# A change to a kernel

A Trainium2 kernel in raw Bass. Each change is traced through the code before it is run; then its result is given, and at the end why.

## The inputs

From the reference program:

~~~python
kernel_name = 'mk_cond_resid_d2_seqx_r2_b13ec0'
~~~

The reference program's inputs, by name, type and shape:

~~~text
x: float32 [8, 1024, 512]
cond_512: float32 [8, 256]
L0_cond_weight: float32 [512, 512]
L0_cond_bias: float32 [512]
L0_cond_affine_w: float32 [512, 256]
L0_cond_affine_b: float32 [512]
L1_cond_k_aff_w: float32 [512, 256]
L1_cond_k_aff_b: float32 [512]
L1_cond_k_w: float32 [512, 512]
L1_cond_k_b: float32 [512]
L1_cond_o_aff_w: float32 [512, 256]
L1_cond_o_aff_b: float32 [512]
L1_cond_o_w: float32 [512, 512]
L1_cond_o_b: float32 [512]
~~~

## The kernel

This version passes the check below. Parts that the changes do not touch are left out, as marked.

~~~python
from contextlib import ExitStack
import concourse.bass as bass
from concourse import mybir
F32 = mybir.dt.float32
F32R = mybir.dt.float32r
ALU = mybir.AluOpType
ACT = mybir.ActivationFunctionType
AX_X = mybir.AxisListType.X
P = 128
HEADS = 16
EPS = 1e-8
CLAMP = 256.0
DMA = 16
def build(nc, xT, condT, wT, affT, aff_b, lin_b, block_ones, token_mask, head_diag, dim_eye, outT):
    F, NT = xT.shape
    SD, B = condT.shape
    HD = F // HEADS
    KB = F // P
    SB = SD // P
    HR = P // HD
    T = 256
    N = NT // T
    PER_BATCH = NT // B // T
    TB = T // HR
    TG = P // HEADS
    NG = T // TG
    GJ = NG // HR
    NC = HEADS + HD
    SU = NG // GJ
    PB = 512 // P
    NPB = GJ // PB
    W = TB // HR
    DEPTH = 4
    NX1 = DEPTH + 1
    NLB = 3
    GAIN = (float(SD) ** -0.5, 1.0, 1.0)
    SCALE = float(HD) ** -0.5
    L0, K, O = range(3)
# ... lines 39 to 41 left out
    with ExitStack() as ctx:
        def sb(name, shape, dt=F32):
            return ctx.enter_context(nc.sbuf_tensor(name, [P] + shape, dt))
        def ps(name, shape):
            return ctx.enter_context(nc.psum_tensor(name, [P] + shape, F32))
        def sem(name):
            return ctx.enter_context(nc.semaphore(name))
# ... lines 49 to 66 left out
        x1_hi, x1_lo = sb("x1_hi", [KB, T], F32R), sb("x1_lo", [KB, T], F32R)
        kx_sb = sb("kx", [2, KB, T])
        k_rhs = sb("k_rhs", [1 + HD // HEADS, TB, HEADS])
        k_bd = sb("k_bd", [TB, HR, HEADS])
        sv_sb = sb("sv", [2, NG, NC])
        mx = sb("mx", [NG])
        mx_hi, mx_lo = sb("mx_hi", [NG], F32R), sb("mx_lo", [NG], F32R)
        md_hi, md_lo = sb("md_hi", [NG, HEADS], F32R), sb("md_lo", [NG, HEADS], F32R)
        ex = sb("ex", [NG, HEADS])
        ex_hi, ex_lo = sb("ex_hi", [NG, HEADS], F32R), sb("ex_lo", [NG, HEADS], F32R)
        rcp = sb("rcp", [NG, HEADS])
        err = sb("err", [NG, HEADS])
        prob = sb("prob", [NG, HEADS])
        p_bd = sb("p_bd", [NG, TG, HEADS])
        y_sb = sb("y", [HEADS, HR, W])
        yr_sb = sb("yr", [KB, T])
        y_hi, y_lo = sb("y_hi", [2, KB, T], F32R), sb("y_lo", [2, KB, T], F32R)
        o_sb = sb("o", [2, KB, T])
        def halves(t, a, b, n=2):
            names = [f"d{d}" for d in range(len(t.shape) - 1)]
            flat = t.rearrange(f"p {' '.join(names)} -> p ({' '.join(names)})")
            return [flat[:, h * a * b:(h + 1) * a * b].rearrange("p (a b) -> p a b", a=a) for h in range(n)]
# ... lines 89 to 96 left out
        ld_first, ld_small = sem("ld_first"), sem("ld_small")
        ld_x = [sem(f"ld_x{i}") for i in range(2)]
        ld_kbd = sem("ld_kbd")
        st_o = [sem(f"st_o{i}") for i in range(2)]
        g_eps, g_zero = sem("g_eps"), sem("g_zero")
        v_eye = sem("v_eye")
        pe_style, v_style = sem("pe_style"), sem("v_style")
# ... lines 104 to 106 left out
        pe_lin, a_lin = sem("pe_lin"), sem("a_lin")
        a_xhi, v_xlo = sem("a_xhi"), sem("v_xlo")
        v_clip, v_x1 = sem("v_clip"), sem("v_x1")
        a_x1hi, v_x1lo = sem("a_x1hi"), sem("v_x1lo")
        a_krhs, v_krhs = sem("a_krhs"), sem("v_krhs")
        pe_s, a_sv = sem("pe_s"), sem("a_sv")
        v_max, v_mhi, v_mlo, v_diag = sem("v_max"), sem("v_mhi"), sem("v_mlo"), sem("v_diag")
        pe_c, v_sub, a_exp = sem("pe_c"), sem("v_sub"), sem("a_exp")
        v_ehi, v_elo, pe_d = sem("v_ehi"), sem("v_elo"), sem("pe_d")
        a_ln, a_rcp, v_err, v_rcp = sem("a_ln"), sem("a_rcp"), sem("v_err"), sem("v_rcp")
        v_prob, v_pbd, a_pbd = sem("v_prob"), sem("v_pbd"), sem("a_pbd")
        pe_pv, a_y, v_yr, a_yr = sem("pe_pv"), sem("a_y"), sem("v_yr"), sem("a_yr")
        a_yhi, v_ylo = sem("a_yhi"), sem("v_ylo")
        v_out = sem("v_out")
        def blocks(l, c, ms=range(KB)):
            return [("lin", l, c, m) for m in ms]
        def score_units(c, js=range(SU)):
            return [("scores", c, j) for j in js]
        def one(step, c):
            return [(step, c)]
        def norms_of(l, ms):
            return [("norms", l, m) for m in ms]
        last = N - 1
        def pe_steps(i):
            return (blocks(L0, i, [0, 1]) + one("max", i - 2) + blocks(L0, i, [2, 3])
                    + blocks(O, i - 4, [0, 1]) + one("sum", i - 2) + blocks(O, i - 4, [2, 3])
                    + blocks(K, i) + score_units(i - 1) + one("pv", i - 2))
        SHARED_K = (0, 1, 2, last)
        SHARED_Y, SHARED_P = N - 3, N - 2
        def k_moved(c):
            shared = len([s for s in SHARED_K if s <= c])
            return 2 * HR * (c + 1) - HR * shared, HR * shared
        pe_program = (
            one("styles", L0) + blocks(L0, 0, [0, 1]) + norms_of(L0, [0]) + blocks(L0, 0, [2])
            + norms_of(L0, [1, 2, 3]) + one("styles", K) + blocks(L0, 0, [3]) + norms_of(K, [0, 1])
# ... lines 142 to 162 left out
                block_no[step[1:]] = len(block_no)
        def done(l, c, m):
            return block_no[(l, c, m)] + 1
        def heads_to_partitions(copy, j):
            y_v = y_sb[:, :, :, :].rearrange("p h b w -> p h (b w)")
            for hr in range(HR):
                inst = copy(yr_sb[HD * hr:HD * (hr + 1), :, j * TB:(j + 1) * TB], y_v[HD * j:HD * (j + 1), hr * KB:(hr + 1) * KB, :])
            return inst
        def kx_to_block(copy, c, part):
            tb, h = part // 2, part % 2
            for hr in range(h * HR // 2, (h + 1) * HR // 2):
                inst = copy(k_rhs[HD * tb:HD * (tb + 1), 0, :, hr * KB:(hr + 1) * KB],
                            kx_sb[HD * hr:HD * (hr + 1), c % 2, :, tb * TB:(tb + 1) * TB].rearrange("p m w -> p w m"))
            return inst
        block = ctx.enter_context(nc.Block())
        @block.sync
        def _(sp):
            def load_x(c):
                if c >= 2:
                    sp.wait_ge(v_x1, 2 * (c - 1))
                sp.dma_start(x_sb[:, c % 2], xT_v[:, :, c * T:(c + 1) * T]).then_inc(ld_x[c % 2], DMA)
            def load_affine(l, landed):
                sp.dma_start(aff_v[l], affT[l].rearrange("(s p) f -> p s f", p=P)).then_inc(landed, DMA)
                sp.dma_start(affb_sb[l][:], aff_b[l]).then_inc(landed, DMA)
            def load_weights(l, h):
                ks = slice(h * KB // 2, (h + 1) * KB // 2)
                sp.dma_start(w_raw[l][:, ks], wT[l].rearrange("(k p) f -> p k f", p=P)[:, ks]).then_inc(
                    ld_w[l][h], DMA)
            def spread_k(c):
                if c == 0:
                    sp.wait_ge(g_zero, 1)
                else:
                    sp.wait_ge(pe_s, SU * c)
                for tb in range(HR):
                    by_act, by_dve = k_moved(c)
                    if c in SHARED_K and tb >= HR // 2:
                        sp.wait_ge(v_krhs, by_dve - 2 * (HR - tb - 1))
                    else:
                        sp.wait_ge(a_krhs, by_act - 2 * ((HR // 2 if c in SHARED_K else HR) - tb - 1))
                    sp.dma_start(k_bd[HD * tb:HD * (tb + 1), :, tb, :],
                                 k_rhs[HD * tb:HD * (tb + 1), 0]).then_inc(ld_kbd, DMA)
            def store(c, h, parts):
                ks = slice(h * KB // parts, (h + 1) * KB // parts)
                sp.wait_ge(v_out, 2 * c + 2 * (h + 1) // parts)
                sp.dma_start(outT_v[:, ks, c * T:(c + 1) * T], o_sb[:, c % 2, ks]).then_inc(st_o[c % 2], DMA)
# ... lines 208 to 223 left out
            for i in range(N):
                if i < 3:
                    load_x(i + 2)
                if i >= 1:
                    spread_k(i - 1)
                if 3 <= i < N - 2:
                    load_x(i + 2)
                if DEPTH <= i < last:
                    store(i - 4, 0, 1)
            spread_k(last)
            for c in range(last - DEPTH, last):
                store(c, 0, 1)
            for h in range(2):
                store(last, h, 2)
            for b in range(2):
                sp.wait_ge(st_o[b], DMA * (len(range(b, N, 2)) + (b == last % 2)))
        @block.gpsimd
        def _(pool):
            pool.memset(eps_sb[:, :], EPS).then_inc(g_eps, 1)
            for l in (K, O):
                for h in range(2):
                    pool.wait_ge(ld_w[l][h], DMA)
                pool.tensor_tensor(w_sq[l], w_raw[l], w_raw[l], ALU.mult).then_inc(g_wsq, 1)
            pool.wait_ge(pe_norm, 1)
            pool.memset(k_bd[:, :, :, :], 0.0).then_inc(g_zero, 1)
# ... lines 249 to 334 left out
            def sums_over_token(c):
                over_token(c, v_elo, ex_hi, ex_lo, pe_d)
# ... lines 337 to 341 left out
        def _(act):
            evacuated = []
            def evacuate(l, c, m, out):
                evacuated.append((l, c, m))
                assert done(l, c, m) == len(evacuated)
                act.wait_ge(pe_lin, done(l, c, m))
                b = c // PER_BATCH
                if c == 0 and m == 0:
                    act.wait_ge(v_demod, l + 1)
                src = lin_ps[:, block_no[(l, c, m)] % NLB, 0:T]
                if l == O:
                    src = src.rearrange("p (j b w) -> p j b w", j=HR, b=HR)
                act.activation(out, src, ACT.Identity, bias=bias_sb[l][:, m:m + 1],
                               scale=demod[l][:, m, b:b + 1]).then_inc(a_lin, 1)
            def hi_part(l, c, h, out, src, raised):
                b = c // PER_BATCH
                if c == 0:
                    act.wait_ge(v_style, l + 1)
                for k in range(h * KB // 2, (h + 1) * KB // 2):
                    a = act.activation(out[:, k], src[:, k], ACT.Copy, scale=style[l][:, k, b:b + 1])
                a.then_inc(raised, 1)
            def x_hi_of(c, h):
                act.wait_ge(ld_x[c % 2], DMA * (c // 2 + 1))
                if c:
                    act.wait_ge(pe_lin, done(L0, c - 1, KB - 1))
                hi_part(L0, c, h, x_hi, x_sb[:, c % 2], a_xhi)
            def weights_hi(l, h):
                ks = slice(h * KB // 2, (h + 1) * KB // 2)
                act.wait_ge(ld_w[l][h], DMA)
                act.activation(w_hi[l][:, ks], w_raw[l][:, ks], ACT.Copy).then_inc(a_whi, 1)
            def copy(out, src):
                return act.activation(out, src, ACT.Copy)
            def ones_rounded(_):
                act.activation(ones_r[:], ones_f[:], ACT.Copy).then_inc(a_ones, 1)
# ... lines 376 to 378 left out
                               ACT.Sqrt, bias=eps_sb[:, 0:1]).then_inc(a_norm, 1)
                if l == O:
                    act.preload_act_table_set("natural_log_exp_and_others")
            def copy_k(c, part):
                if part == 0:
                    act.wait_ge(a_lin, done(K, c, KB - 1))
                    if c:
                        act.wait_ge(pe_s, SU * c)
                kx_to_block(copy, c, part).then_inc(a_krhs, 1)
            act.preload_act_table_set("sqrt_and_others")
            x_hi_of(0, 0)
            weights_hi(L0, 0)
# ... lines 391 to 398 left out
            def guess_reciprocal(c):
                act.wait_ge(pe_d, c + 1)
                act.activation(rcp[:], cd_ps[:, :].rearrange("p (g h) -> p g h", h=HEADS), ACT.Ln).then_inc(a_ln, 1)
                act.wait_ge(a_ln, c + 1)
                act.activation(rcp[:], rcp[:], ACT.Exp, scale=-1.0).then_inc(a_rcp, 1)
            def x1_hi_of(c, h):
                if c and h == 0:
                    act.wait_ge(pe_lin, done(K, c - 1, KB - 1))
                act.wait_ge(v_x1, 2 * c + h + 1)
                hi_part(K, c, h, x1_hi, x1_sb[:, c % NX1], a_x1hi)
            def y_hi_of(c, h):
                act.wait_ge(v_yr, c + 1)
                if c >= SHARED_Y:
                    act.wait_ge(a_yr, c - SHARED_Y + 1)
                if c >= 2:
                    act.wait_ge(pe_lin, done(O, c - 2, KB - 1))
                hi_part(O, c, h, y_hi[:, c % 2], yr_sb, a_yhi)
# ... lines 416 to 424 left out
                               ACT.Copy).then_inc(a_sv, 1)
            def evacuate_y(c, k):
                if c and k == 0:
                    act.wait_ge(v_yr, c)
                    if c > SHARED_Y:
                        act.wait_ge(a_yr, c - SHARED_Y)
                act.wait_ge(pe_pv, NPB * c + k + 1)
                act.activation(y_sb[:, :, :, k * 2 * PB:(k + 1) * 2 * PB].rearrange("p h b w -> p w b h"),
                               y_ps[:, k, :].rearrange("p (w b h) -> p w b h", b=HR, h=HEADS),
                               ACT.Copy).then_inc(a_y, 1)
            def exponentials(c):
                act.wait_ge(v_sub, c + 1)
                act.activation(ex[:], ex[:], ACT.Exp, scale=SCALE).then_inc(a_exp, 1)
            def spread_some(c):
                act.wait_ge(v_prob, c + 1)
                act.wait_ge(pe_pv, NPB * c)
                for t in range(TG // 2, TG):
                    a = act.activation(p_bd[:, :, t, :], prob[:], ACT.Copy, scale=tok_mask[:, t:t + 1])
                a.then_inc(a_pbd, 1)
            def copy_some_y(c):
                act.wait_ge(a_y, NPB * (c + 1))
                act.wait_ge(a_yhi, 2 * c)
                act.wait_ge(v_ylo, 2 * c)
                for j in range(HR // 2, HR):
                    a = heads_to_partitions(copy, j)
                a.then_inc(a_yr, 1)
            def l0_out(c, m):
                if m == 0 and c >= NX1:
                    act.wait_ge(v_out, 2 * (c - DEPTH))
                if m == 0 and c in (1, 3):
                    act.wait_ge(pe_norm, 2 if c == 1 else 3)
                evacuate(L0, c, m, x1_sb[:, c % NX1, m])
            def k_out(c, m):
                if m == 0 and c >= 2:
                    act.wait_ge(a_krhs, k_moved(c - 2)[0])
                    act.wait_ge(v_krhs, k_moved(c - 2)[1])
                evacuate(K, c, m, kx_sb[:, c % 2, m])
            def o_out(c, m):
                if m == 0 and c >= 2:
                    act.wait_ge(st_o[c % 2], DMA * (c // 2))
                evacuate(O, c, m, o_sb[:, c % 2, m].rearrange("p (b j w) -> p j b w", b=HR, j=HR))
            def act_steps(i):
                c0, c1, c2, c3, c4 = range(i, i - 5, -1)
                return [
                    (c0, l0_out, 0), (c1, copy_k, 2), (c1, copy_k, 3), (c0, l0_out, 1), (c1, copy_k, 4),
                    (c0, l0_out, 2), (c2, exponentials), (c0, l0_out, 3), (c1, copy_k, 5), (c0, x1_hi_of, 0),
                    (c4, o_out, 0), (c0, x1_hi_of, 1), (c4, o_out, 1), (c2, guess_reciprocal),
                    (c1, copy_k, 6), (c4, o_out, 2), (c1, copy_k, 7), (c4, o_out, 3),
                    (c0, k_out, 0), (c0, k_out, 1), (c0, k_out, 2), (c0, k_out, 3),
                    (i + 1, x_hi_of, 0), (c1, evacuate_scores, 0), (i + 1, x_hi_of, 1),
                    (c1, evacuate_scores, 1), (c3, y_hi_of, 0), (c1, evacuate_scores, 2), (c3, y_hi_of, 1),
                    (c1, evacuate_scores, 3), (c2, evacuate_y, 0), (c0, copy_k, 0), (c2, evacuate_y, 1),
                    (c0, copy_k, 1)]
            act_head = [
                (0, l0_out, 0), (0, l0_out, 1), (1, x_hi_of, 0), (1, x_hi_of, 1), (O, weights_hi, 0), (0, l0_out, 2),
                (0, x1_hi_of, 0), (0, l0_out, 3), (1, l0_out, 0), (0, ones_rounded), (K, roots), (1, l0_out, 1),
                (0, x1_hi_of, 1), (1, l0_out, 2), (1, l0_out, 3), (2, x_hi_of, 0), (O, weights_hi, 1),
                (2, x_hi_of, 1), (O, roots), (0, k_out, 0), (0, k_out, 1), (0, k_out, 2), (0, k_out, 3),
                (1, x1_hi_of, 0), (0, copy_k, 0), (0, copy_k, 1), (0, copy_k, 2), (2, l0_out, 0), (0, copy_k, 3),
                (1, x1_hi_of, 1), (2, l0_out, 1), (2, l0_out, 2), (2, l0_out, 3), (1, k_out, 0), (1, k_out, 1),
                (3, x_hi_of, 0), (2, x1_hi_of, 0), (1, k_out, 2), (0, evacuate_scores, 0), (1, k_out, 3),
                (2, x1_hi_of, 1), (0, evacuate_scores, 1), (3, x_hi_of, 1), (1, copy_k, 0), (0, evacuate_scores, 2),
                (0, evacuate_scores, 3), (1, copy_k, 1), (3, l0_out, 0), (3, l0_out, 1), (0, exponentials),
                (3, l0_out, 2), (3, l0_out, 3), (1, copy_k, 2), (1, copy_k, 3), (0, guess_reciprocal),
                (4, x_hi_of, 0), (2, k_out, 0), (2, k_out, 1), (4, x_hi_of, 1), (1, evacuate_scores, 0),
                (1, evacuate_scores, 1), (3, x1_hi_of, 0), (2, k_out, 2), (2, k_out, 3), (3, x1_hi_of, 1),
                (1, evacuate_scores, 2), (1, evacuate_scores, 3), (2, copy_k, 0), (2, copy_k, 1), (3, k_out, 0),
                (0, evacuate_y, 0), (0, evacuate_y, 1), (2, copy_k, 2), (3, k_out, 1), (2, copy_k, 3),
                (1, exponentials), (3, k_out, 2), (4, l0_out, 0), (4, l0_out, 1), (1, guess_reciprocal),
                (2, evacuate_scores, 0), (3, k_out, 3), (2, evacuate_scores, 1), (2, evacuate_scores, 2),
                (0, y_hi_of, 0), (0, y_hi_of, 1), (2, evacuate_scores, 3), (4, l0_out, 2), (3, copy_k, 0),
                (3, copy_k, 1), (4, x1_hi_of, 0), (1, evacuate_y, 0), (1, evacuate_y, 1), (3, copy_k, 2),
                (4, l0_out, 3), (3, copy_k, 3), (2, exponentials), (3, copy_k, 4), (3, copy_k, 5), (4, x1_hi_of, 1),
                (0, o_out, 0), (0, o_out, 1), (0, o_out, 2), (3, copy_k, 6), (2, guess_reciprocal), (0, o_out, 3),
                (3, copy_k, 7), (5, x_hi_of, 0), (4, k_out, 0), (1, y_hi_of, 0), (4, k_out, 1),
                (3, evacuate_scores, 0), (3, evacuate_scores, 1), (3, evacuate_scores, 2), (1, y_hi_of, 1),
                (5, x_hi_of, 1), (3, evacuate_scores, 3), (4, k_out, 2), (4, k_out, 3), (4, copy_k, 0),
                (4, copy_k, 1), (2, evacuate_y, 0), (2, evacuate_y, 1)]
            act_tail = [
                (last - 1, copy_k, 2), (last - 1, copy_k, 3), (last - 2, exponentials), (last, l0_out, 0),
                (last - 1, copy_k, 4), (last - 1, copy_k, 5), (last, l0_out, 1), (last, l0_out, 2),
                (last, l0_out, 3), (last, x1_hi_of, 0), (last, x1_hi_of, 1), (last - 4, o_out, 0),
                (last - 4, o_out, 1), (last - 1, copy_k, 6), (last - 1, copy_k, 7), (last - 2, guess_reciprocal),
                (last, k_out, 0), (last, k_out, 1), (last - 1, evacuate_scores, 0), (last, k_out, 2),
                (last - 3, y_hi_of, 0), (last - 1, evacuate_scores, 1), (last, k_out, 3), (last - 3, y_hi_of, 1),
                (last, copy_k, 0), (last - 1, evacuate_scores, 2), (last - 1, evacuate_scores, 3), (last, copy_k, 1),
                (last, copy_k, 2), (last, copy_k, 3), (last - 4, o_out, 2), (last - 2, evacuate_y, 0),
                (last - 2, evacuate_y, 1), (last - 2, copy_some_y), (last - 1, exponentials), (last - 2, y_hi_of, 0),
                (last - 4, o_out, 3), (last - 3, o_out, 0), (last, evacuate_scores, 0), (last, evacuate_scores, 1),
                (last - 1, guess_reciprocal), (last - 2, y_hi_of, 1), (last - 3, o_out, 1), (last - 3, o_out, 2),
                (last, evacuate_scores, 2), (last - 1, spread_some), (last, evacuate_scores, 3),
                (last - 3, o_out, 3), (last - 2, o_out, 0), (last - 1, evacuate_y, 0), (last - 1, evacuate_y, 1),
                (last - 1, copy_some_y), (last, exponentials), (last - 2, o_out, 1), (last - 1, y_hi_of, 0),
                (last - 1, y_hi_of, 1), (last, guess_reciprocal), (last - 2, o_out, 2), (last, spread_some),
                (last - 2, o_out, 3), (last - 1, o_out, 0), (last - 1, o_out, 1), (last, evacuate_y, 0),
                (last, evacuate_y, 1), (last, copy_some_y), (last, y_hi_of, 0), (last, y_hi_of, 1),
                (last - 1, o_out, 2), (last - 1, o_out, 3), (last, o_out, 0), (last, o_out, 1), (last, o_out, 2),
                (last, o_out, 3)]
            for c, step, *args in act_head + [s for i in range(DEPTH + 1, last) for s in act_steps(i)] + act_tail:
                step(c, *args)
        @block.vector
        def _(dve):
# ... lines 527 to 533 left out
            def x_lo_of(c, h):
                lo_part(L0, c, h, x_lo, x_sb[:, c % 2], x_hi, a_xhi, v_xlo)
            def x1_lo_of(c, h):
                lo_part(K, c, h, x1_lo, x1_sb[:, c % NX1], x1_hi, a_x1hi, v_x1lo)
            def y_lo_of(c, h):
                lo_part(O, c, h, y_lo[:, c % 2], yr_sb, y_hi[:, c % 2], a_yhi, v_ylo)
# ... lines 540 to 547 left out
            def weights_lo(l, h):
                ks = slice(h * KB // 2, (h + 1) * KB // 2)
                dve.wait_ge(a_whi, 2 * l + h + 1)
                dve.tensor_tensor(w_lo[l][:, ks], w_raw[l][:, ks], w_hi[l][:, ks], ALU.subtract).then_inc(v_wlo, 1)
            def demod_of(l):
                dve.wait_ge(a_norm, l + 1)
                dve.reciprocal(demod[l][:], norm[l][:]).then_inc(v_demod, 1)
# ... lines 555 to 564 left out
            dve.tensor_copy(
                k_rhs[:, 1:], eye[:].rearrange("p (e i) -> p e i", i=HEADS).unsqueeze(2).to_broadcast(
                    [P, HD // HEADS, TB, HEADS])).then_inc(v_eye, 1)
            def copy_y(c, h):
                if h and c >= SHARED_Y:
                    return
                dve.wait_ge(a_y, NPB * (c + 1))
                if c:
                    dve.wait_ge(a_yhi, 2 * c)
                    dve.wait_ge(v_ylo, 2 * c)
                for j in range(h * HR // 2, (h + 1) * HR // 2):
                    v = heads_to_partitions(dve.tensor_copy, j)
                if h or c >= SHARED_Y:
                    v.then_inc(v_yr, 1)
            def copy_k(c):
                dve.wait_ge(a_lin, done(K, c, KB - 1))
                if c:
                    dve.wait_ge(pe_s, SU * c)
                for part in range(HR, 2 * HR):
                    kx_to_block(dve.tensor_copy, c, part).then_inc(v_krhs, 1)
            def make_x1(c, h):
                x1h = x1_sb[:, c % NX1, h * half:(h + 1) * half]
                dve.wait_ge(a_lin, done(L0, c, (h + 1) * half - 1))
                dve.tensor_scalar(x1h, x1h, CLAMP, -CLAMP, ALU.min, ALU.max).then_inc(v_clip, 1)
                dve.wait_ge(v_clip, 2 * c + h + 1)
                dve.tensor_tensor(x1h, x1h, x_sb[:, c % 2, h * half:(h + 1) * half], ALU.add).then_inc(v_x1, 1)
# ... lines 591 to 603 left out
            def finish(c, h):
                oh = o_sb[:, c % 2, h * half:(h + 1) * half]
                dve.wait_ge(a_lin, done(O, c, (h + 1) * half - 1))
                dve.tensor_tensor(oh, oh, x1_sb[:, c % NX1, h * half:(h + 1) * half], ALU.add).then_inc(v_out, 1)
# ... lines 608 to 634 left out
            def dve_steps(i):
                c0, c1, c2, c3, c4 = range(i, i - 5, -1)
                return [
                    (c2, subtract_maxima), (c0, make_x1, 0), (c2, split_exponentials), (c0, make_x1, 1),
                    (c0, x1_lo_of, 0), (c3, copy_y, 0), (c0, x1_lo_of, 1),
                    (c2, refine_reciprocal), (c4, finish, 0), (c2, spread_probabilities), (c4, finish, 1),
                    (c3, copy_y, 1), (i + 1, x_lo_of, 0), (i + 1, x_lo_of, 1),
                    (c3, y_lo_of, 0), (c3, y_lo_of, 1), (c1, maxima)]
            dve_head = [
                (K, style_of), (0, make_x1, 0), (1, x_lo_of, 0), (1, x_lo_of, 1), (0, make_x1, 1), (O, style_of),
                (1, make_x1, 0), (0, x1_lo_of, 0), (0, x1_lo_of, 1), (K, demod_of), (O, weights_lo, 0),
                (O, demod_of), (O, weights_lo, 1), (1, make_x1, 1), (2, x_lo_of, 0), (2, x_lo_of, 1), (0, copy_k),
                (1, x1_lo_of, 0), (1, x1_lo_of, 1), (2, make_x1, 0), (3, x_lo_of, 0), (2, make_x1, 1),
                (2, x1_lo_of, 0), (2, x1_lo_of, 1), (3, x_lo_of, 1), (1, copy_k), (0, maxima), (0, subtract_maxima),
                (0, split_exponentials), (3, make_x1, 0), (0, refine_reciprocal), (0, spread_probabilities),
                (3, make_x1, 1), (3, x1_lo_of, 0), (4, x_lo_of, 0), (4, x_lo_of, 1), (3, x1_lo_of, 1), (1, maxima),
                (2, copy_k), (1, subtract_maxima), (0, copy_y, 0), (1, split_exponentials), (0, copy_y, 1),
                (4, make_x1, 0), (1, refine_reciprocal), (1, spread_probabilities), (0, y_lo_of, 0), (0, y_lo_of, 1),
                (2, maxima), (2, subtract_maxima), (4, make_x1, 1), (2, split_exponentials), (4, x1_lo_of, 0),
                (1, copy_y, 0), (4, x1_lo_of, 1), (2, refine_reciprocal), (1, copy_y, 1), (2, spread_probabilities),
                (0, finish, 0), (0, finish, 1), (5, x_lo_of, 0), (5, x_lo_of, 1), (3, maxima), (1, y_lo_of, 0),
                (1, y_lo_of, 1)]
            dve_tail = [
                (last - 2, subtract_maxima), (last - 2, split_exponentials), (last, make_x1, 0), (last, make_x1, 1),
                (last, x1_lo_of, 0), (last, x1_lo_of, 1), (last - 3, copy_y, 0), (last - 4, finish, 0),
                (last - 2, refine_reciprocal), (last - 3, copy_y, 1), (last - 2, spread_probabilities),
                (last - 3, y_lo_of, 0), (last, copy_k), (last - 1, maxima), (last - 3, y_lo_of, 1),
                (last - 2, copy_y, 0), (last - 1, subtract_maxima), (last - 1, split_exponentials),
                (last - 2, y_lo_of, 0), (last - 4, finish, 1), (last - 1, refine_reciprocal), (last - 2, y_lo_of, 1),
                (last - 1, spread_probabilities), (last - 3, finish, 0), (last, maxima), (last, subtract_maxima),
                (last - 1, copy_y, 0), (last, split_exponentials), (last - 3, finish, 1), (last - 1, y_lo_of, 0),
                (last - 1, y_lo_of, 1), (last, refine_reciprocal), (last, spread_probabilities), (last, copy_y, 0),
                (last - 2, finish, 0), (last - 2, finish, 1), (last - 1, finish, 0), (last, y_lo_of, 0),
                (last, y_lo_of, 1), (last - 1, finish, 1), (last, finish, 0), (last, finish, 1)]
            for c, step, *args in dve_head + [s for i in range(DEPTH + 1, last) for s in dve_steps(i)] + dve_tail:
                step(c, *args)
FIRST, SMALL = 3, 2 * 2 + 3 + 4
_LAYERS = (("L0_cond_weight", "L0_cond_affine_w", "L0_cond_affine_b", "L0_cond_bias"),
           ("L1_cond_k_w", "L1_cond_k_aff_w", "L1_cond_k_aff_b", "L1_cond_k_b"),
           ("L1_cond_o_w", "L1_cond_o_aff_w", "L1_cond_o_aff_b", "L1_cond_o_b"))
def kernel(**inputs):
# ... lines 676 to 679 left out
    B, L, F = x.shape
    part = np.arange(P)
# ... lines 682 to 687 left out
    HD = F // HEADS
# ... lines 689 to 693 left out
    d = {n: nc.dram_tensor(n, a.shape, mybir.dt.from_np(a.dtype), kind="ExternalInput").ap() for n, a in arrays.items()}
    outT = nc.dram_tensor("outT", (F, B * L), F32, kind="ExternalOutput").ap()
# ... lines 696 to 701 left out
~~~

## The check

Each version is built for the chip and then run in the instruction-level simulator with its race detector on. The run must end, and the outputs must be finite and agree with the reference within bounds. A version can fail by a data race, a semaphore race, a deadlock, NaN or inf, wrong values, a read of memory that it has not written, or a refusal by the build. The simulator fills memory that was never written with NaN and refuses most reads of bytes that still belong to an earlier tile.

## Change 1, to the kernel above

~~~diff
--- before.py
+++ after.py
@@ -67,13 +67,14 @@
         x1_hi, x1_lo = sb("x1_hi", [KB, T], F32R), sb("x1_lo", [KB, T], F32R)
         kx_sb = sb("kx", [2, KB, T])
         k_rhs = sb("k_rhs", [1 + HD // HEADS, TB, HEADS])
+        k_st = sb("k_st", [HEADS, TB])
         k_bd = sb("k_bd", [TB, HR, HEADS])
         sv_sb = sb("sv", [2, NG, NC])
         mx = sb("mx", [NG])
         mx_hi, mx_lo = sb("mx_hi", [NG], F32R), sb("mx_lo", [NG], F32R)
         md_hi, md_lo = sb("md_hi", [NG, HEADS], F32R), sb("md_lo", [NG, HEADS], F32R)
         ex = sb("ex", [NG, HEADS])
-        ex_hi, ex_lo = sb("ex_hi", [NG, HEADS], F32R), sb("ex_lo", [NG, HEADS], F32R)
+        ex_hi, ex_lo = md_hi, md_lo
         rcp = sb("rcp", [NG, HEADS])
         err = sb("err", [NG, HEADS])
         prob = sb("prob", [NG, HEADS])
@@ -82,6 +83,8 @@
         yr_sb = sb("yr", [KB, T])
         y_hi, y_lo = sb("y_hi", [2, KB, T], F32R), sb("y_lo", [2, KB, T], F32R)
         o_sb = sb("o", [2, KB, T])
+        k_dram = nc.dram_tensor("k_turned", (2, F, T), F32).ap()
+        y_dram = nc.dram_tensor("y_turned", (2, F, T), F32).ap()
         def halves(t, a, b, n=2):
             names = [f"d{d}" for d in range(len(t.shape) - 1)]
             flat = t.rearrange(f"p {' '.join(names)} -> p ({' '.join(names)})")
@@ -97,6 +100,8 @@
         ld_first, ld_small = sem("ld_first"), sem("ld_small")
         ld_x = [sem(f"ld_x{i}") for i in range(2)]
         ld_kbd = sem("ld_kbd")
+        k_out_landed, k_in_landed = sem("k_out_landed"), sem("k_in_landed")
+        y_out_landed, y_in_landed = sem("y_out_landed"), sem("y_in_landed")
         st_o = [sem(f"st_o{i}") for i in range(2)]
         g_eps, g_zero = sem("g_eps"), sem("g_zero")
         v_eye = sem("v_eye")
@@ -108,14 +113,14 @@
         a_xhi, v_xlo = sem("a_xhi"), sem("v_xlo")
         v_clip, v_x1 = sem("v_clip"), sem("v_x1")
         a_x1hi, v_x1lo = sem("a_x1hi"), sem("v_x1lo")
-        a_krhs, v_krhs = sem("a_krhs"), sem("v_krhs")
+        v_krhs = sem("v_krhs")
         pe_s, a_sv = sem("pe_s"), sem("a_sv")
         v_max, v_mhi, v_mlo, v_diag = sem("v_max"), sem("v_mhi"), sem("v_mlo"), sem("v_diag")
         pe_c, v_sub, a_exp = sem("pe_c"), sem("v_sub"), sem("a_exp")
         v_ehi, v_elo, pe_d = sem("v_ehi"), sem("v_elo"), sem("pe_d")
         a_ln, a_rcp, v_err, v_rcp = sem("a_ln"), sem("a_rcp"), sem("v_err"), sem("v_rcp")
         v_prob, v_pbd, a_pbd = sem("v_prob"), sem("v_pbd"), sem("a_pbd")
-        pe_pv, a_y, v_yr, a_yr = sem("pe_pv"), sem("a_y"), sem("v_yr"), sem("a_yr")
+        pe_pv, a_y = sem("pe_pv"), sem("a_y")
         a_yhi, v_ylo = sem("a_yhi"), sem("v_ylo")
         v_out = sem("v_out")
         def blocks(l, c, ms=range(KB)):
@@ -131,11 +136,7 @@
             return (blocks(L0, i, [0, 1]) + one("max", i - 2) + blocks(L0, i, [2, 3])
                     + blocks(O, i - 4, [0, 1]) + one("sum", i - 2) + blocks(O, i - 4, [2, 3])
                     + blocks(K, i) + score_units(i - 1) + one("pv", i - 2))
-        SHARED_K = (0, 1, 2, last)
-        SHARED_Y, SHARED_P = N - 3, N - 2
-        def k_moved(c):
-            shared = len([s for s in SHARED_K if s <= c])
-            return 2 * HR * (c + 1) - HR * shared, HR * shared
+        SHARED_P = N - 2
         pe_program = (
             one("styles", L0) + blocks(L0, 0, [0, 1]) + norms_of(L0, [0]) + blocks(L0, 0, [2])
             + norms_of(L0, [1, 2, 3]) + one("styles", K) + blocks(L0, 0, [3]) + norms_of(K, [0, 1])
@@ -163,17 +164,6 @@
                 block_no[step[1:]] = len(block_no)
         def done(l, c, m):
             return block_no[(l, c, m)] + 1
-        def heads_to_partitions(copy, j):
-            y_v = y_sb[:, :, :, :].rearrange("p h b w -> p h (b w)")
-            for hr in range(HR):
-                inst = copy(yr_sb[HD * hr:HD * (hr + 1), :, j * TB:(j + 1) * TB], y_v[HD * j:HD * (j + 1), hr * KB:(hr + 1) * KB, :])
-            return inst
-        def kx_to_block(copy, c, part):
-            tb, h = part // 2, part % 2
-            for hr in range(h * HR // 2, (h + 1) * HR // 2):
-                inst = copy(k_rhs[HD * tb:HD * (tb + 1), 0, :, hr * KB:(hr + 1) * KB],
-                            kx_sb[HD * hr:HD * (hr + 1), c % 2, :, tb * TB:(tb + 1) * TB].rearrange("p m w -> p w m"))
-            return inst
         block = ctx.enter_context(nc.Block())
         @block.sync
         def _(sp):
@@ -188,19 +178,42 @@
                 ks = slice(h * KB // 2, (h + 1) * KB // 2)
                 sp.dma_start(w_raw[l][:, ks], wT[l].rearrange("(k p) f -> p k f", p=P)[:, ks]).then_inc(
                     ld_w[l][h], DMA)
+            def k_to_dram(c):
+                sp.wait_ge(a_lin, done(K, c, KB - 1))
+                if c >= 2:
+                    sp.wait_ge(k_in_landed, DMA * HR * (c - 1))
+                sp.dma_start(k_dram[c % 2].rearrange("(k p) t -> p k t", p=P), kx_sb[:, c % 2]).then_inc(
+                    k_out_landed, DMA)
+            def k_from_dram(c):
+                sp.wait_ge(k_out_landed, DMA * (c + 1))
+                if c:
+                    sp.wait_ge(v_krhs, c)
+                for tb in range(HR):
+                    sp.dma_start(k_st[HD * tb:HD * (tb + 1)],
+                                 k_dram[c % 2].rearrange("(n d) t -> d n t", d=HD)[:, :, tb * TB:(tb + 1) * TB]
+                                 ).then_inc(k_in_landed, DMA)
             def spread_k(c):
                 if c == 0:
                     sp.wait_ge(g_zero, 1)
-                else:
-                    sp.wait_ge(pe_s, SU * c)
+                sp.wait_ge(v_krhs, c + 1)
                 for tb in range(HR):
-                    by_act, by_dve = k_moved(c)
-                    if c in SHARED_K and tb >= HR // 2:
-                        sp.wait_ge(v_krhs, by_dve - 2 * (HR - tb - 1))
-                    else:
-                        sp.wait_ge(a_krhs, by_act - 2 * ((HR // 2 if c in SHARED_K else HR) - tb - 1))
                     sp.dma_start(k_bd[HD * tb:HD * (tb + 1), :, tb, :],
                                  k_rhs[HD * tb:HD * (tb + 1), 0]).then_inc(ld_kbd, DMA)
+            def y_to_dram(c):
+                sp.wait_ge(a_y, NPB * (c + 1))
+                if c >= 2:
+                    sp.wait_ge(y_in_landed, DMA * (c - 1))
+                for j in range(HR):
+                    sp.dma_start(y_dram[c % 2].rearrange("(n d) t -> d n t", d=HD)[:, :, j * TB:(j + 1) * TB],
+                                 y_sb[HD * j:HD * (j + 1), :, :, :].rearrange("p n b w -> p n (b w)")
+                                 ).then_inc(y_out_landed, DMA)
+            def y_from_dram(c):
+                sp.wait_ge(y_out_landed, DMA * HR * (c + 1))
+                if c:
+                    sp.wait_ge(a_yhi, 2 * c)
+                    sp.wait_ge(v_ylo, 2 * c)
+                sp.dma_start(yr_sb[:, :, :], y_dram[c % 2].rearrange("(k p) t -> p k t", p=P)).then_inc(
+                    y_in_landed, DMA)
             def store(c, h, parts):
                 ks = slice(h * KB // parts, (h + 1) * KB // parts)
                 sp.wait_ge(v_out, 2 * c + 2 * (h + 1) // parts)
@@ -225,14 +238,30 @@
                 if i < 3:
                     load_x(i + 2)
                 if i >= 1:
+                    k_to_dram(i - 1)
+                    k_from_dram(i - 1)
+                if i >= 3:
+                    y_to_dram(i - 3)
+                    y_from_dram(i - 3)
+                if i >= 1:
                     spread_k(i - 1)
                 if 3 <= i < N - 2:
                     load_x(i + 2)
                 if DEPTH <= i < last:
                     store(i - 4, 0, 1)
+            k_to_dram(last)
+            k_from_dram(last)
+            y_to_dram(last - 2)
+            y_from_dram(last - 2)
             spread_k(last)
-            for c in range(last - DEPTH, last):
-                store(c, 0, 1)
+            store(last - 4, 0, 1)
+            y_to_dram(last - 1)
+            y_from_dram(last - 1)
+            store(last - 3, 0, 1)
+            y_to_dram(last)
+            y_from_dram(last)
+            store(last - 2, 0, 1)
+            store(last - 1, 0, 1)
             for h in range(2):
                 store(last, h, 2)
             for b in range(2):
@@ -379,12 +408,6 @@
                                ACT.Sqrt, bias=eps_sb[:, 0:1]).then_inc(a_norm, 1)
                 if l == O:
                     act.preload_act_table_set("natural_log_exp_and_others")
-            def copy_k(c, part):
-                if part == 0:
-                    act.wait_ge(a_lin, done(K, c, KB - 1))
-                    if c:
-                        act.wait_ge(pe_s, SU * c)
-                kx_to_block(copy, c, part).then_inc(a_krhs, 1)
             act.preload_act_table_set("sqrt_and_others")
             x_hi_of(0, 0)
             weights_hi(L0, 0)
@@ -407,9 +430,7 @@
                 act.wait_ge(v_x1, 2 * c + h + 1)
                 hi_part(K, c, h, x1_hi, x1_sb[:, c % NX1], a_x1hi)
             def y_hi_of(c, h):
-                act.wait_ge(v_yr, c + 1)
-                if c >= SHARED_Y:
-                    act.wait_ge(a_yr, c - SHARED_Y + 1)
+                act.wait_ge(y_in_landed, DMA * (c + 1))
                 if c >= 2:
                     act.wait_ge(pe_lin, done(O, c - 2, KB - 1))
                 hi_part(O, c, h, y_hi[:, c % 2], yr_sb, a_yhi)
@@ -425,9 +446,7 @@
                                ACT.Copy).then_inc(a_sv, 1)
             def evacuate_y(c, k):
                 if c and k == 0:
-                    act.wait_ge(v_yr, c)
-                    if c > SHARED_Y:
-                        act.wait_ge(a_yr, c - SHARED_Y)
+                    act.wait_ge(y_out_landed, DMA * HR * c)
                 act.wait_ge(pe_pv, NPB * c + k + 1)
                 act.activation(y_sb[:, :, :, k * 2 * PB:(k + 1) * 2 * PB].rearrange("p h b w -> p w b h"),
                                y_ps[:, k, :].rearrange("p (w b h) -> p w b h", b=HR, h=HEADS),
@@ -441,13 +460,6 @@
                 for t in range(TG // 2, TG):
                     a = act.activation(p_bd[:, :, t, :], prob[:], ACT.Copy, scale=tok_mask[:, t:t + 1])
                 a.then_inc(a_pbd, 1)
-            def copy_some_y(c):
-                act.wait_ge(a_y, NPB * (c + 1))
-                act.wait_ge(a_yhi, 2 * c)
-                act.wait_ge(v_ylo, 2 * c)
-                for j in range(HR // 2, HR):
-                    a = heads_to_partitions(copy, j)
-                a.then_inc(a_yr, 1)
             def l0_out(c, m):
                 if m == 0 and c >= NX1:
                     act.wait_ge(v_out, 2 * (c - DEPTH))
@@ -456,8 +468,7 @@
                 evacuate(L0, c, m, x1_sb[:, c % NX1, m])
             def k_out(c, m):
                 if m == 0 and c >= 2:
-                    act.wait_ge(a_krhs, k_moved(c - 2)[0])
-                    act.wait_ge(v_krhs, k_moved(c - 2)[1])
+                    act.wait_ge(k_out_landed, DMA * (c - 1))
                 evacuate(K, c, m, kx_sb[:, c % 2, m])
             def o_out(c, m):
                 if m == 0 and c >= 2:
@@ -466,58 +477,58 @@
             def act_steps(i):
                 c0, c1, c2, c3, c4 = range(i, i - 5, -1)
                 return [
-                    (c0, l0_out, 0), (c1, copy_k, 2), (c1, copy_k, 3), (c0, l0_out, 1), (c1, copy_k, 4),
-                    (c0, l0_out, 2), (c2, exponentials), (c0, l0_out, 3), (c1, copy_k, 5), (c0, x1_hi_of, 0),
+                    (c0, l0_out, 0), (c0, l0_out, 1),
+                    (c0, l0_out, 2), (c2, exponentials), (c0, l0_out, 3), (c0, x1_hi_of, 0),
                     (c4, o_out, 0), (c0, x1_hi_of, 1), (c4, o_out, 1), (c2, guess_reciprocal),
-                    (c1, copy_k, 6), (c4, o_out, 2), (c1, copy_k, 7), (c4, o_out, 3),
+                    (c4, o_out, 2), (c4, o_out, 3),
                     (c0, k_out, 0), (c0, k_out, 1), (c0, k_out, 2), (c0, k_out, 3),
                     (i + 1, x_hi_of, 0), (c1, evacuate_scores, 0), (i + 1, x_hi_of, 1),
                     (c1, evacuate_scores, 1), (c3, y_hi_of, 0), (c1, evacuate_scores, 2), (c3, y_hi_of, 1),
-                    (c1, evacuate_scores, 3), (c2, evacuate_y, 0), (c0, copy_k, 0), (c2, evacuate_y, 1),
-                    (c0, copy_k, 1)]
+                    (c1, evacuate_scores, 3), (c2, evacuate_y, 0), (c2, evacuate_y, 1),
+                    ]
             act_head = [
                 (0, l0_out, 0), (0, l0_out, 1), (1, x_hi_of, 0), (1, x_hi_of, 1), (O, weights_hi, 0), (0, l0_out, 2),
                 (0, x1_hi_of, 0), (0, l0_out, 3), (1, l0_out, 0), (0, ones_rounded), (K, roots), (1, l0_out, 1),
                 (0, x1_hi_of, 1), (1, l0_out, 2), (1, l0_out, 3), (2, x_hi_of, 0), (O, weights_hi, 1),
                 (2, x_hi_of, 1), (O, roots), (0, k_out, 0), (0, k_out, 1), (0, k_out, 2), (0, k_out, 3),
-                (1, x1_hi_of, 0), (0, copy_k, 0), (0, copy_k, 1), (0, copy_k, 2), (2, l0_out, 0), (0, copy_k, 3),
+                (1, x1_hi_of, 0), (2, l0_out, 0),
                 (1, x1_hi_of, 1), (2, l0_out, 1), (2, l0_out, 2), (2, l0_out, 3), (1, k_out, 0), (1, k_out, 1),
                 (3, x_hi_of, 0), (2, x1_hi_of, 0), (1, k_out, 2), (0, evacuate_scores, 0), (1, k_out, 3),
-                (2, x1_hi_of, 1), (0, evacuate_scores, 1), (3, x_hi_of, 1), (1, copy_k, 0), (0, evacuate_scores, 2),
-                (0, evacuate_scores, 3), (1, copy_k, 1), (3, l0_out, 0), (3, l0_out, 1), (0, exponentials),
-                (3, l0_out, 2), (3, l0_out, 3), (1, copy_k, 2), (1, copy_k, 3), (0, guess_reciprocal),
+                (2, x1_hi_of, 1), (0, evacuate_scores, 1), (3, x_hi_of, 1), (0, evacuate_scores, 2),
+                (0, evacuate_scores, 3), (3, l0_out, 0), (3, l0_out, 1), (0, exponentials),
+                (3, l0_out, 2), (3, l0_out, 3), (0, guess_reciprocal),
                 (4, x_hi_of, 0), (2, k_out, 0), (2, k_out, 1), (4, x_hi_of, 1), (1, evacuate_scores, 0),
                 (1, evacuate_scores, 1), (3, x1_hi_of, 0), (2, k_out, 2), (2, k_out, 3), (3, x1_hi_of, 1),
-                (1, evacuate_scores, 2), (1, evacuate_scores, 3), (2, copy_k, 0), (2, copy_k, 1), (3, k_out, 0),
-                (0, evacuate_y, 0), (0, evacuate_y, 1), (2, copy_k, 2), (3, k_out, 1), (2, copy_k, 3),
+                (1, evacuate_scores, 2), (1, evacuate_scores, 3), (3, k_out, 0),
+                (0, evacuate_y, 0), (0, evacuate_y, 1), (3, k_out, 1),
                 (1, exponentials), (3, k_out, 2), (4, l0_out, 0), (4, l0_out, 1), (1, guess_reciprocal),
                 (2, evacuate_scores, 0), (3, k_out, 3), (2, evacuate_scores, 1), (2, evacuate_scores, 2),
-                (0, y_hi_of, 0), (0, y_hi_of, 1), (2, evacuate_scores, 3), (4, l0_out, 2), (3, copy_k, 0),
-                (3, copy_k, 1), (4, x1_hi_of, 0), (1, evacuate_y, 0), (1, evacuate_y, 1), (3, copy_k, 2),
-                (4, l0_out, 3), (3, copy_k, 3), (2, exponentials), (3, copy_k, 4), (3, copy_k, 5), (4, x1_hi_of, 1),
-                (0, o_out, 0), (0, o_out, 1), (0, o_out, 2), (3, copy_k, 6), (2, guess_reciprocal), (0, o_out, 3),
-                (3, copy_k, 7), (5, x_hi_of, 0), (4, k_out, 0), (1, y_hi_of, 0), (4, k_out, 1),
+                (0, y_hi_of, 0), (0, y_hi_of, 1), (2, evacuate_scores, 3), (4, l0_out, 2),
+                (4, x1_hi_of, 0), (1, evacuate_y, 0), (1, evacuate_y, 1),
+                (4, l0_out, 3), (2, exponentials), (4, x1_hi_of, 1),
+                (0, o_out, 0), (0, o_out, 1), (0, o_out, 2), (2, guess_reciprocal), (0, o_out, 3),
+                (5, x_hi_of, 0), (4, k_out, 0), (1, y_hi_of, 0), (4, k_out, 1),
                 (3, evacuate_scores, 0), (3, evacuate_scores, 1), (3, evacuate_scores, 2), (1, y_hi_of, 1),
-                (5, x_hi_of, 1), (3, evacuate_scores, 3), (4, k_out, 2), (4, k_out, 3), (4, copy_k, 0),
-                (4, copy_k, 1), (2, evacuate_y, 0), (2, evacuate_y, 1)]
+                (5, x_hi_of, 1), (3, evacuate_scores, 3), (4, k_out, 2), (4, k_out, 3),
+                (2, evacuate_y, 0), (2, evacuate_y, 1)]
             act_tail = [
-                (last - 1, copy_k, 2), (last - 1, copy_k, 3), (last - 2, exponentials), (last, l0_out, 0),
-                (last - 1, copy_k, 4), (last - 1, copy_k, 5), (last, l0_out, 1), (last, l0_out, 2),
+                (last - 2, exponentials), (last, l0_out, 0),
+                (last, l0_out, 1), (last, l0_out, 2),
                 (last, l0_out, 3), (last, x1_hi_of, 0), (last, x1_hi_of, 1), (last - 4, o_out, 0),
-                (last - 4, o_out, 1), (last - 1, copy_k, 6), (last - 1, copy_k, 7), (last - 2, guess_reciprocal),
+                (last - 4, o_out, 1), (last - 2, guess_reciprocal),
                 (last, k_out, 0), (last, k_out, 1), (last - 1, evacuate_scores, 0), (last, k_out, 2),
                 (last - 3, y_hi_of, 0), (last - 1, evacuate_scores, 1), (last, k_out, 3), (last - 3, y_hi_of, 1),
-                (last, copy_k, 0), (last - 1, evacuate_scores, 2), (last - 1, evacuate_scores, 3), (last, copy_k, 1),
-                (last, copy_k, 2), (last, copy_k, 3), (last - 4, o_out, 2), (last - 2, evacuate_y, 0),
-                (last - 2, evacuate_y, 1), (last - 2, copy_some_y), (last - 1, exponentials), (last - 2, y_hi_of, 0),
+                (last - 1, evacuate_scores, 2), (last - 1, evacuate_scores, 3),
+                (last - 4, o_out, 2), (last - 2, evacuate_y, 0),
+                (last - 2, evacuate_y, 1), (last - 1, exponentials), (last - 2, y_hi_of, 0),
                 (last - 4, o_out, 3), (last - 3, o_out, 0), (last, evacuate_scores, 0), (last, evacuate_scores, 1),
                 (last - 1, guess_reciprocal), (last - 2, y_hi_of, 1), (last - 3, o_out, 1), (last - 3, o_out, 2),
                 (last, evacuate_scores, 2), (last - 1, spread_some), (last, evacuate_scores, 3),
                 (last - 3, o_out, 3), (last - 2, o_out, 0), (last - 1, evacuate_y, 0), (last - 1, evacuate_y, 1),
-                (last - 1, copy_some_y), (last, exponentials), (last - 2, o_out, 1), (last - 1, y_hi_of, 0),
+                (last, exponentials), (last - 2, o_out, 1), (last - 1, y_hi_of, 0),
                 (last - 1, y_hi_of, 1), (last, guess_reciprocal), (last - 2, o_out, 2), (last, spread_some),
                 (last - 2, o_out, 3), (last - 1, o_out, 0), (last - 1, o_out, 1), (last, evacuate_y, 0),
-                (last, evacuate_y, 1), (last, copy_some_y), (last, y_hi_of, 0), (last, y_hi_of, 1),
+                (last, evacuate_y, 1), (last, y_hi_of, 0), (last, y_hi_of, 1),
                 (last - 1, o_out, 2), (last - 1, o_out, 3), (last, o_out, 0), (last, o_out, 1), (last, o_out, 2),
                 (last, o_out, 3)]
             for c, step, *args in act_head + [s for i in range(DEPTH + 1, last) for s in act_steps(i)] + act_tail:
@@ -565,23 +576,11 @@
             dve.tensor_copy(
                 k_rhs[:, 1:], eye[:].rearrange("p (e i) -> p e i", i=HEADS).unsqueeze(2).to_broadcast(
                     [P, HD // HEADS, TB, HEADS])).then_inc(v_eye, 1)
-            def copy_y(c, h):
-                if h and c >= SHARED_Y:
-                    return
-                dve.wait_ge(a_y, NPB * (c + 1))
-                if c:
-                    dve.wait_ge(a_yhi, 2 * c)
-                    dve.wait_ge(v_ylo, 2 * c)
-                for j in range(h * HR // 2, (h + 1) * HR // 2):
-                    v = heads_to_partitions(dve.tensor_copy, j)
-                if h or c >= SHARED_Y:
-                    v.then_inc(v_yr, 1)
-            def copy_k(c):
-                dve.wait_ge(a_lin, done(K, c, KB - 1))
+            def turn_k(c):
+                dve.wait_ge(k_in_landed, DMA * HR * (c + 1))
                 if c:
                     dve.wait_ge(pe_s, SU * c)
-                for part in range(HR, 2 * HR):
-                    kx_to_block(dve.tensor_copy, c, part).then_inc(v_krhs, 1)
+                dve.tensor_copy(k_rhs[:, 0], k_st[:, :, :].rearrange("p n w -> p w n")).then_inc(v_krhs, 1)
             def make_x1(c, h):
                 x1h = x1_sb[:, c % NX1, h * half:(h + 1) * half]
                 dve.wait_ge(a_lin, done(L0, c, (h + 1) * half - 1))
@@ -635,35 +634,35 @@
             def dve_steps(i):
                 c0, c1, c2, c3, c4 = range(i, i - 5, -1)
                 return [
-                    (c2, subtract_maxima), (c0, make_x1, 0), (c2, split_exponentials), (c0, make_x1, 1),
-                    (c0, x1_lo_of, 0), (c3, copy_y, 0), (c0, x1_lo_of, 1),
+                    (c2, subtract_maxima), (c1, turn_k), (c0, make_x1, 0), (c2, split_exponentials), (c0, make_x1, 1),
+                    (c0, x1_lo_of, 0), (c0, x1_lo_of, 1),
                     (c2, refine_reciprocal), (c4, finish, 0), (c2, spread_probabilities), (c4, finish, 1),
-                    (c3, copy_y, 1), (i + 1, x_lo_of, 0), (i + 1, x_lo_of, 1),
+                    (i + 1, x_lo_of, 0), (i + 1, x_lo_of, 1),
                     (c3, y_lo_of, 0), (c3, y_lo_of, 1), (c1, maxima)]
             dve_head = [
                 (K, style_of), (0, make_x1, 0), (1, x_lo_of, 0), (1, x_lo_of, 1), (0, make_x1, 1), (O, style_of),
                 (1, make_x1, 0), (0, x1_lo_of, 0), (0, x1_lo_of, 1), (K, demod_of), (O, weights_lo, 0),
-                (O, demod_of), (O, weights_lo, 1), (1, make_x1, 1), (2, x_lo_of, 0), (2, x_lo_of, 1), (0, copy_k),
+                (O, demod_of), (O, weights_lo, 1), (1, make_x1, 1), (2, x_lo_of, 0), (2, x_lo_of, 1), (0, turn_k),
                 (1, x1_lo_of, 0), (1, x1_lo_of, 1), (2, make_x1, 0), (3, x_lo_of, 0), (2, make_x1, 1),
-                (2, x1_lo_of, 0), (2, x1_lo_of, 1), (3, x_lo_of, 1), (1, copy_k), (0, maxima), (0, subtract_maxima),
+                (2, x1_lo_of, 0), (2, x1_lo_of, 1), (3, x_lo_of, 1), (1, turn_k), (0, maxima), (0, subtract_maxima),
                 (0, split_exponentials), (3, make_x1, 0), (0, refine_reciprocal), (0, spread_probabilities),
                 (3, make_x1, 1), (3, x1_lo_of, 0), (4, x_lo_of, 0), (4, x_lo_of, 1), (3, x1_lo_of, 1), (1, maxima),
-                (2, copy_k), (1, subtract_maxima), (0, copy_y, 0), (1, split_exponentials), (0, copy_y, 1),
+                (2, turn_k), (1, subtract_maxima), (1, split_exponentials),
                 (4, make_x1, 0), (1, refine_reciprocal), (1, spread_probabilities), (0, y_lo_of, 0), (0, y_lo_of, 1),
                 (2, maxima), (2, subtract_maxima), (4, make_x1, 1), (2, split_exponentials), (4, x1_lo_of, 0),
-                (1, copy_y, 0), (4, x1_lo_of, 1), (2, refine_reciprocal), (1, copy_y, 1), (2, spread_probabilities),
+                (4, x1_lo_of, 1), (2, refine_reciprocal), (2, spread_probabilities),
                 (0, finish, 0), (0, finish, 1), (5, x_lo_of, 0), (5, x_lo_of, 1), (3, maxima), (1, y_lo_of, 0),
                 (1, y_lo_of, 1)]
             dve_tail = [
                 (last - 2, subtract_maxima), (last - 2, split_exponentials), (last, make_x1, 0), (last, make_x1, 1),
-                (last, x1_lo_of, 0), (last, x1_lo_of, 1), (last - 3, copy_y, 0), (last - 4, finish, 0),
-                (last - 2, refine_reciprocal), (last - 3, copy_y, 1), (last - 2, spread_probabilities),
-                (last - 3, y_lo_of, 0), (last, copy_k), (last - 1, maxima), (last - 3, y_lo_of, 1),
-                (last - 2, copy_y, 0), (last - 1, subtract_maxima), (last - 1, split_exponentials),
+                (last, x1_lo_of, 0), (last, x1_lo_of, 1), (last - 4, finish, 0),
+                (last - 2, refine_reciprocal), (last - 2, spread_probabilities),
+                (last - 3, y_lo_of, 0), (last, turn_k), (last - 1, maxima), (last - 3, y_lo_of, 1),
+                (last - 1, subtract_maxima), (last - 1, split_exponentials),
                 (last - 2, y_lo_of, 0), (last - 4, finish, 1), (last - 1, refine_reciprocal), (last - 2, y_lo_of, 1),
                 (last - 1, spread_probabilities), (last - 3, finish, 0), (last, maxima), (last, subtract_maxima),
-                (last - 1, copy_y, 0), (last, split_exponentials), (last - 3, finish, 1), (last - 1, y_lo_of, 0),
-                (last - 1, y_lo_of, 1), (last, refine_reciprocal), (last, spread_probabilities), (last, copy_y, 0),
+                (last, split_exponentials), (last - 3, finish, 1), (last - 1, y_lo_of, 0),
+                (last - 1, y_lo_of, 1), (last, refine_reciprocal), (last, spread_probabilities),
                 (last - 2, finish, 0), (last - 2, finish, 1), (last - 1, finish, 0), (last, y_lo_of, 0),
                 (last, y_lo_of, 1), (last - 1, finish, 1), (last, finish, 0), (last, finish, 1)]
             for c, step, *args in dve_head + [s for i in range(DEPTH + 1, last) for s in dve_steps(i)] + dve_tail:
~~~

### Trace

1. The diff, hunk by hunk.
   - Buffers: `k_st` is added, `ex_hi, ex_lo` become names for `md_hi, md_lo`, and DRAM scratch `k_dram`, `y_dram` of (2, F, T) is added.
   - Semaphores: four `*_landed` are added; `a_krhs`, `v_yr`, `a_yr` go.
   - `SHARED_K`, `SHARED_Y`, `k_moved`, `heads_to_partitions`, `kx_to_block` go.
   - Sync queue: new `k_to_dram`, `k_from_dram`, `y_to_dram`, `y_from_dram`; `spread_k` has new waits; the loop has a new order.
   - Scalar queue: `copy_k` and `copy_some_y` are removed from code and lists; `y_hi_of`, `evacuate_y`, `k_out` get new waits.
   - Vector queue: `copy_y` goes, `copy_k` becomes `turn_k`, and the lists are edited.

2. Constants: the four `m` values give KB=4, so F=512, HD=32, HR=4, T=256, TB=64, NG=32, SU=4, NPB=2. `k_st` adds 16*64*4 = 4096 bytes per partition; the dropped pair frees 2*32*16*4 = 4096. Space is unchanged.

3. Is the aliasing safe? In the Vector lists the order is maxima(c), subtract(c), split(c), refine(c), maxima(c+1) everywhere: the head for 0 to 2, the steady step (c2 items, then `(c1, maxima)`), and the tail. The printed chain is `exponentials` on `v_sub`, then `guess_reciprocal` on `pe_d`. The bodies of subtract_maxima, split_exponentials and refine_reciprocal are left out. If refine waits on the reciprocal guess, PE has finished the sums before the next maximum is written. No printed line shows an overlap.

4. Are the shapes and layout right? `k_dram[c % 2].rearrange("(n d) t -> d n t", d=HD)[:, :, tb*64:...]` is [32, 16, 64], equal to `k_st[32*tb:32*(tb+1)]`. The old column was hr*4+m for feature m*128+hr*32+d; the new column is n = m*4+hr. So the head order changes. On the way back, the old code took column hr*4+m to yr partition group hr, block m; the new code puts column n at row n*32+d. Both ends use one permutation, and `k_bd` is copied from the same `k_rhs`. The scores code is left out, so only consistency at the two ends is shown. The token order `n (b w)` is the same as in the old `y_v`.

5. Are operands legal? The DMAs move SBUF to DRAM and back with partitions in dim 0, and PSUM is not touched. `turn_k` is a Vector copy, SBUF to SBUF, [128, 64, 16] on both sides.

6. Are the DRAM round trips ordered? The Trainium skill's DMA page says a DMA that reads what another wrote needs the full completion count. `k_from_dram(c)` waits `k_out_landed` >= 16*(c+1); `turn_k` waits `k_in_landed` >= 64*(c+1); `y_from_dram` waits `y_out_landed` >= 64*(c+1); `y_hi_of` waits `y_in_landed` >= 16*(c+1). Each is a full sum.

7. Can two chunks' DMAs share a count? `k_from_dram(c+1)` is issued only after `v_krhs` >= c+1, which `turn_k(c)` raises after seeing all 64*(c+1). `y_from_dram(c+1)` waits `a_yhi` >= 2*(c+1), raised after the previous landing. `k_to_dram(c+1)` follows the wait on `k_out_landed` for c in the same queue. No mixing.

8. Are buffers reused too early? `k_out(2)` waits `k_out_landed` >= 16, chunk 0's store. `k_to_dram(2)` waits `k_in_landed` >= 64, chunk 0's loads. `evacuate_y(1)` waits `y_out_landed` >= 64. `k_st` for chunk 1 waits `v_krhs` >= 1. `k_rhs` for chunk 1 waits `pe_s` >= 4. These match.

9. Does every chunk get a `turn_k`? The removed Scalar code moved half of chunks 0, 1, 2 and last, and all of every other chunk; Vector had `copy_k` only for those four. Now `turn_k` must run N times, in order, because `spread_k(c)` waits `v_krhs` >= c + 1.
   - Head: `(0, turn_k)`, `(1, turn_k)`, `(2, turn_k)`.
   - Steady: `(c1, turn_k)` for i from DEPTH+1 = 5 to last-1 gives chunks 4 to last-2.
   - Tail: `(last, turn_k)`.
   Chunks 3 and last-1 are in no list. In `act_head` the removed entries `(3, copy_k, 0)` to `(3, copy_k, 7)` were chunk 3's movers, and nothing replaces them.

10. Run the early part to see where that bites. Sync i=1: `k_to_dram(0)`, `k_from_dram(0)`, then `spread_k(0)` at `v_krhs` = 1. i=2: chunk 1, value 2. i=3: chunk 2, `y_to_dram(0)`, `y_from_dram(0)`, `spread_k(2)` at value 3. Could i=3 stall on `a_y`? The old Scalar list had `(0, evacuate_y, 1)` before `(2, copy_k, 2)`, so pv(0) could not depend on scores(2). It passes.

11. Sync i=4: `k_to_dram(3)` waits K of chunk 3, evacuated by `(3, k_out, 3)`. `k_from_dram(3)` needs `v_krhs` >= 3, which is met. `y_to_dram(1)` follows `evacuate_y(1)`, and `y_from_dram(1)` needs `a_yhi` and `v_ylo` >= 2, met by chunk 0. Then `spread_k(3)` executes `sp.wait_ge(v_krhs, 4)`. The count is 3.

12. Could a later `turn_k` supply the fourth increment? The next one on Vector is `turn_k(4)`, at i=5. It waits `k_in_landed` >= 64*5 = 320. At most four chunks were loaded, giving 256. The fifth load is `k_from_dram(4)`, in Sync iteration 5, behind the blocked `spread_k(3)` in one queue. So Sync waits for Vector and Vector for Sync, a cycle visible in printed lines alone. Vector may stop sooner, at `(3, maxima)`, whose body is left out.

13. Does anything else raise `v_krhs`? The only printed increment is in `turn_k`, and all three step lists are printed. Even past chunk 3, last-1 would leave the tail short by another.

14. Remaining places: the tail interleaves `store` with the y trips, and the final waits on `st_o` keep their counts. These are not reached.

15. Weighing: the cycle at chunk 3 holds on every schedule, independent of timing. The alias and the head permutation show no printed fault. The forecast is a hang in which Sync waits for `v_krhs` = 4 and Vector for `k_in_landed` = 320 or earlier.

Verdict before the run: it deadlocks (chance of passing: 3 in 100).

### Result

The version deadlocked.

~~~text
DeadlockException: Deadlock detected!
simulate(): machine quiescent with 22 timeline(s) still parked — deadlock:
  core 0 I-10272: parked on SemWait { wait: SyncWait { sync_type: semaphore, id: 140, ant_name: Some("pe_s"), wait_mode: sem_ge_imm, wait_value: Some(13), wait_reg: None }, receive_overhead_ns: 8 }
  core 0 I-12529: parked on SemWait { wait: SyncWait { sync_type: semaphore, id: 133, ant_name: Some("a_xhi"), wait_mode: sem_ge_imm, wait_value: Some(12), wait_reg: None }, receive_overhead_ns: 7 }
[cut]
~~~

## Trying a fix

Step 9 found this fault: chunks 3 and last - 1 have no `turn_k`. The parked `pe_s` >= 13 is SU * 3 + 1, chunk 3's first score unit; `a_xhi` >= 12 is likely `(5, x_lo_of, 1)` behind it. The message is cut. Both missing entries are needed.

~~~diff
--- before.py
+++ after.py
@@ -650,10 +650,10 @@
                 (2, turn_k), (1, subtract_maxima), (1, split_exponentials),
                 (4, make_x1, 0), (1, refine_reciprocal), (1, spread_probabilities), (0, y_lo_of, 0), (0, y_lo_of, 1),
-                (2, maxima), (2, subtract_maxima), (4, make_x1, 1), (2, split_exponentials), (4, x1_lo_of, 0),
+                (2, maxima), (3, turn_k), (2, subtract_maxima), (4, make_x1, 1), (2, split_exponentials), (4, x1_lo_of, 0),
                 (4, x1_lo_of, 1), (2, refine_reciprocal), (2, spread_probabilities),
                 (0, finish, 0), (0, finish, 1), (5, x_lo_of, 0), (5, x_lo_of, 1), (3, maxima), (1, y_lo_of, 0),
                 (1, y_lo_of, 1)]
             dve_tail = [
-                (last - 2, subtract_maxima), (last - 2, split_exponentials), (last, make_x1, 0), (last, make_x1, 1),
+                (last - 2, subtract_maxima), (last - 1, turn_k), (last - 2, split_exponentials), (last, make_x1, 0), (last, make_x1, 1),
                 (last, x1_lo_of, 0), (last, x1_lo_of, 1), (last - 4, finish, 0),
                 (last - 2, refine_reciprocal), (last - 2, spread_probabilities),
~~~

Each chunk now raises `v_krhs` once, in order. `(3, turn_k)` needs only chunk 3's loads, which Sync issues before its next Vector-dependent waits, and scores of chunk 2, which `(2, maxima)` likely already needs. The tail entry copies the steady order. Risks are the unseen Tensor order around the last y trips, which `spread_k(last)` now follows, and the alias or head order, hidden until now. No space changes. A pass is more likely than not. Chance of passing: 82 in 100.

The patched version passed the check.

The run confirms that the two inserted entries let the program end with values within bounds; it was not run on a chip. They cure the fault and add no wait beyond those in `turn_k`. No run tested the tail entry alone. The forecast's "before its next Vector-dependent waits" is inexact: `k_from_dram(3)` itself waits for `v_krhs` >= 3, already raised by `(2, turn_k)`. Its Tensor order and `(2, maxima)` dependence were guesses at left-out lines. Its words on the last y trips are too wide: `spread_k(last)` follows only the trip of chunk last - 2 in that group, and those of last - 1 and last are issued after it.

## Why change 1 failed

The rule comes from the code: every awaited count needs an increment. Before the change, chunks 3 and last - 1 were moved by Scalar's `copy_k` parts 0 to 7, which raised `a_krhs`, and `spread_k` waited for that count on them. A chip would hang too, since the missing increment is missing on any schedule; not run there.

The trace in hindsight. Step 9 decided it, by counting over head, steady loop and tail. The printed part of the message does not show Sync's wait for `v_krhs` >= 4; that wait is read from the code, and how chunk 3's scores wait for `spread_k(3)` is in left-out lines. One possibility that step 12 left open is not borne out: it says "Vector may stop sooner, at `(3, maxima)`", while the message likely shows a stop at `(5, x_lo_of, 1)`, which precedes `(3, maxima)` in `dve_head`.

The run settles step 10's doubt about i=3: the parked wait on `pe_s` lies beyond chunk 2's scores. Step 3's alias and step 4's head permutation rested on left-out bodies; the patched version keeps both, so the check accepts them there. The gap at last - 1, named in steps 9 and 13, was not reached in the failing run; the patched version closes it.

To carry over. When work shared between two engines is merged into one step, count that step over head, steady loop and tail. Every chunk that a cumulative wait such as `v_krhs` >= c + 1 expects must have one.
